# A change to a kernel

A Trainium2 kernel in raw Bass. Each change is traced through the code before it is run; then its result is given, and at the end why.

## The inputs

From the reference program:

~~~python
kernel_name = 'mk_seq_preln_d1_jaxref_r8_8e1583'
~~~

The reference program's inputs, by name, type and shape:

~~~text
L0_attn_x: float32 [16, 256, 128]
L0_attn_Wq: float32 [128, 128]
L0_attn_bq: float32 [128]
L0_attn_Wk: float32 [128, 128]
L0_attn_bk: float32 [128]
L0_attn_Wv: float32 [128, 128]
L0_attn_bv: float32 [128]
L0_attn_Wo: float32 [128, 128]
L0_attn_bo: float32 [128]
L0_ffn_Wg: float32 [128, 8]
L0_ffn_Ws1: float32 [128, 256]
L0_ffn_Ws3: float32 [128, 256]
L0_ffn_Ws2: float32 [256, 128]
L0_ffn_We1: float32 [8, 128, 256]
L0_ffn_We3: float32 [8, 128, 256]
L0_ffn_We2: float32 [8, 256, 128]
~~~

## The kernel

This version passes the check below. Parts that the changes do not touch are left out, as marked.

~~~python
from contextlib import ExitStack
import concourse.bass as bass
from concourse import mybir
ALU = mybir.AluOpType
ACT = mybir.ActivationFunctionType
AX = mybir.AxisListType
F32 = mybir.dt.float32
F32R = mybir.dt.float32r
P = 128
NB = 16
S = 256
D = 128
H = 16
DH = 8
G = 4
J = 4
TT = S // P
NT = NB * TT
F = 256
FH = F // P
NE = 8
NEX = NE + 1
CH = 512
NCH = NB * S // CH
CT = CH // P
KA = 96
KB = 104
NBUF = 3
SCALE = float(DH) ** -0.5
EPS = 1e-5
C_ROPE = 0
C_IDENT = C_ROPE + 2 * S
C_MASK = C_IDENT + P
C_ALL = C_MASK + J
def layer_kernel(nc, x, w_att, b_cols, bv, bo, Wg, w_up, w_down, const, out):
    with ExitStack() as ctx:
        def sb(name, shape, dt=F32):
            return ctx.enter_context(nc.sbuf_tensor(name, shape, dt))
        def sem(name):
            return ctx.enter_context(nc.semaphore(name))
        X = sb("X", [P, NT, D])
        cst = sb("cst", [P, C_ALL])
        wraw = sb("wraw", [P, 6, D])
# ... lines 44 to 46 left out
        stat = sb("stat", [P, TT, 6])
        mv = sb("mv", [P, TT, 2])
        veps = sb("veps", [P, TT])
        rstd = sb("rstd", [P, TT])
        halves = sb("halves", [P, TT])
        stat2 = sb("stat2", [P, TT, 6])
        mv2 = sb("mv2", [P, TT, 2])
        veps2 = sb("veps2", [P, TT])
        rstd2 = sb("rstd2", [P, TT])
        xn = sb("xn", [P, TT, D])
        xn2 = sb("xn2", [P, TT, D])
# ... lines 58 to 60 left out
        HL = sb("HL", [P, 2, 2, S], F32R)
        QK = sb("QK", [P, NBUF, 2, G, S], F32R)
        KZ = sb("KZ", [P, NBUF, G, J, S], F32R)
        VX = sb("VX", [P, NBUF, TT, H, 32])
        MX = sb("MX", [P, TT, H])
        MHL = sb("MHL", [P, TT, G, 2, J], F32R)
        MT = sb("MT", [32, S], F32R)
        PR = sb("PR", [P, 8, TT, S])
        UT = sb("UT", [P, G, S])
# ... lines 70 to 73 left out
        XH = sb("XH", [P, NB * S], F32R)
        XL = sb("XL", [P, NB * S], F32R)
        GE = sb("GE", [P, NT, NE])
        WHL = sb("WHL", [P, NT, 2, NE], F32R)
        WC = sb("WC", [P, CT, 2 * NE])
# ... lines 79 to 82 left out
        UPW, DNW = NEX * 2 * F, NEX * FH * D
# ... lines 84 to 87 left out
        SEL = qk_flat[0:2 * NE, 2 * DNW:2 * DNW + NE * P].rearrange("p (e m) -> p e m", e=NE)
        WT = qk_flat[0:2 * NE, 2 * DNW + NE * P:2 * DNW + NE * P + CH]
# ... lines 90 to 93 left out
        def rtile(n, width=NE):
            return vx_flat[:, n * NT * NE:n * NT * NE + NT * width].rearrange("p (t e) -> p t e", t=NT)
        gate, rank, wsel, wpart = rtile(0), rtile(1), rtile(2), rtile(3)
        beats = vx_flat[:, 4 * NT * NE:12 * NT * NE].rearrange("p (t e j) -> p t e j", t=NT, e=NE)
        wsum, wrec = GE[:, :, 0:1], GE[:, :, 1:2]
        ps = ctx.enter_context(nc.psum_tensor("ps", [P, 8, 512], F32))
        SA, SB, PU, PM = 0, 2, 5, 6
        ld = sem("ld")
        wld = sem("wld")
        xld = sem("xld")
        setup_dve = sem("setup_dve")
        setup_pool = sem("setup_pool")
        ve1 = sem("ve1"); ve2 = sem("ve2"); st1 = sem("st1"); mv1 = sem("mv1"); rs1 = sem("rs1")
        st2 = sem("st2"); mvs2 = sem("mvs2"); rs2 = sem("rs2")
        xn_ok = sem("xn_ok")
        xn2_ok = sem("xn2_ok")
        xt_ok = sem("xt_ok")
        xnT_ok = sem("xnT_ok")
# ... lines 112 to 114 left out
        bo_ok = sem("bo_ok")
# ... lines 116 to 119 left out
        mx_ok = sem("mx_ok")
        mh_ok = sem("mh_ok"); ml_ok = sem("ml_ok")
        mt_ok = sem("mt_ok")
# ... lines 123 to 133 left out
        wo_ok = sem("wo_ok")
        x2_ok = sem("x2_ok")
        xt2_ok = sem("xt2_ok"); xf_ok = sem("xf_ok"); xh_ok = sem("xh_ok"); xl_ok = sem("xl_ok")
# ... lines 137 to 150 left out
        HV = NEX * FH
        G0, U0, Y0, M0 = 0, 2, 4, 5
        rope = cst[:, C_ROPE:C_ROPE + 2 * S].rearrange("p (a t) -> p a t", a=2)
        ident = cst[:, C_IDENT:C_IDENT + P]
        def mask(j):
            return cst[:, C_MASK + j:C_MASK + j + 1]
        x_v = x.rearrange("b (a p) d -> p (b a) d", p=P)
        out_v = out.rearrange("b (a p) d -> p (b a) d", p=P)
        XLOADS = 4
        per_load = NT // XLOADS
        NLD = 6
        STACKS = 3 * G
        def wrow_bank(e):
            return M0 + (e % 2 if e < 3 else (e + 1) % 2)
        def tiles(b):
            return bass.ds(b * TT, TT)
        def stages(i):
            return (0 <= i + 2 < NB, 0 <= i + 1 < NB, 0 <= i < NB, 0 <= i - 1 < NB, 0 <= i - 2 < NB)
        def run(eng, iteration):
            first = NBUF - 1
            turns = (NB - 3 - first) // NBUF
            for i in range(-2, first):
                iteration(i, i % NBUF, stages(i), i)
            with eng.Fori(first, first + (turns - 1) * NBUF + 1, NBUF) as base:
                for r in range(NBUF):
                    iteration(base + r, (first + r) % NBUF, (True,) * 5, first)
            for i in range(first + turns * NBUF, NB + 2):
                iteration(i, i % NBUF, stages(i), i)
        block = ctx.enter_context(nc.Block())
        @block.sync
        def _(sp):
            for n in range(XLOADS):
                part = slice(n * per_load, (n + 1) * per_load)
                sp.dma_start(X[:, part, :], x_v[:, part, :]).then_inc(xld, 16)
            sp.dma_start(wraw[:, :, :], w_att.rearrange("p (n d) -> p n d", n=6)).then_inc(ld, 16)
            sp.dma_start(cst[:, :], const).then_inc(ld, 16)
            sp.dma_start(wg[:, :], Wg).then_inc(ld, 16)
            sp.dma_start(bcol[:, :], b_cols).then_inc(ld, 16)
            for n, b in enumerate((bv, bo)):
                sp.dma_start(brow[:, n, :], b.rearrange("(o d) -> o d", o=1).broadcast_to([P, D])).then_inc(ld, 16)
            sp.dma_start(up_raw[:, :, :], w_up).then_inc(wld, 16)
            sp.dma_start(dn_raw[:, :, :, :], w_down).then_inc(wld, 16)
            def iteration(i, ph, has, _):
                front, _, scores, _, _ = has
                if scores:
                    sp.wait_ge(mts_ok, i + 1)
                    for g in range(G):
                        sp.dma_start(QK[KA:KB, ph, 0, g, :].bitcast(F32), MT[8 * g:8 * g + 8, :].bitcast(F32)).then_inc(sh_ok, 16)
                if front:
                    f, pf = i + 2, (ph + 2) % NBUF
                    sp.wait_ge(lo_ok, f + 1)
                    flat = HL[:, :, :, :].rearrange("p a b t -> p (a b) t")
                    for r, (q, k) in enumerate(((0, 2), (1, 2), (0, 3))):
                        for g in range(G):
                            sp.dma_start(QK[32 * r:32 * r + 32, pf, :, g, :].bitcast(F32),
                                         flat[32 * g:32 * g + 32, q:k + 1:k - q, :].bitcast(F32)).then_inc(qk_ok, 16)
            run(sp, iteration)
            def store(c):
                sp.wait_ge(y_ok, c + 1)
                sp.dma_start(out_v[:, bass.ds(c * CT, CT), :], X[:, bass.ds(c * CT, CT), :]).then_inc(out_ok, 16)
            with sp.Fori(0, NCH, 1) as c:
                store(c)
            sp.wait_ge(out_ok, 16 * NCH)
        @block.gpsimd
        def _(pool):
            pool.memset(VX[:, :, :, :, :], 0.0).then_inc(setup_pool, 1)
            pool.wait_ge(setup_pool, 1)
            pool.memset(VX[:, :, :, :, DH:DH + 1], 1.0).then_inc(setup_pool, 1)
            pool.wait_ge(ld, 16 * NLD)
            pool.wait_ge(setup_dve, NBUF + 1)
            def root(b, v, r, ready, done):
                pool.wait_ge(ready, b + 1)
                pool.tensor_tensor(r[:, :], v[:, :], halves[:, :], op=ALU.pow).then_inc(done, 1)
            root(0, veps, rstd, ve1, rs1)
            def iteration(i, ph, has, _):
                front, _, _, _, gates = has
                if gates:
                    root(i - 2, veps2, rstd2, ve2, rs2)
                if front:
                    f, pf = i + 2, (ph + 2) % NBUF
                    pool.wait_ge(xn_ok, f + 1)
                    pool.tensor_tensor(X[:, tiles(f), :], X[:, tiles(f), :],
                                       brow[:, 1:2, :].broadcast_to([P, TT, D]), op=ALU.add).then_inc(bo_ok, 1)
                    pool.wait_ge(rk_ok, f + 1)
                    pool.wait_ge(rq_ok, f + 1)
                    pool.tensor_tensor(rc[:, :, :], rc[:, :, :], rs[:, :, :], op=ALU.add).then_inc(rot_ok, 1)
                    pool.wait_ge(hi_ok, f + 1)
                    pool.tensor_tensor(HL[:, :, 1, :], rc[:, :, :], HL[:, :, 0, :].bitcast(F32),
                                       op=ALU.subtract).then_inc(lo_ok, 1)
                if gates:
                    t = i - 2
                    pool.wait_ge(xh_ok, t + 1)
                    tok = bass.ds(t * S, S)
                    pool.tensor_tensor(XL[:, tok], xf[:, :], XH[:, tok].bitcast(F32),
                                       op=ALU.subtract).then_inc(xl_ok, 1)
                if front:
                    pool.wait_ge(qk_ok, 16 * STACKS * (f + 1))
                    if not isinstance(i, int) or i + 3 < NB:
                        root(i + 3, veps, rstd, ve1, rs1)
                    for j in range(J):
                        last = pool.tensor_scalar(KZ[:, pf, :, j, :], QK[:, pf, 1, :, :].bitcast(F32),
                                                  mask(j), 1.0, ALU.mult, ALU.mult)
                    last.then_inc(kz_ok, 1)
            run(pool, iteration)
            pool.wait_ge(sb_ok, NB * H)
            for e in range(NEX):
                pool.wait_ge(wh_ok, e + 1)
                pool.tensor_tensor(w_up_part[1][:, e, :], up_raw[:, e, :], w_up_part[0][:, e, :].bitcast(F32),
                                   op=ALU.subtract)
                pool.tensor_tensor(w_dn_part[1][:, e, :, :], dn_raw[:, e, :, :],
                                   w_dn_part[0][:, e, :, :].bitcast(F32), op=ALU.subtract).then_inc(wl_ok, 1)
            def chunk(c):
                for q in range(FH, HV):
                    e = q // FH
                    pool.wait_ge(h_ok, c * HV + q - 1)
                    pool.wait_ge(wb_ok, c * NE + e)
                    pool.wait_ge(si_ok, c * HV + q + 1)
                    pool.tensor_tensor(silw[:, q % 2, :], silu[:, q % 2, :], wrow[:, (e - 1) % 2, :],
                                       op=ALU.mult).then_inc(sw_ok, 1)
            chunk(0)
            with pool.Fori(1, NCH, 1) as c:
                chunk(c)
        @block.scalar
        def _(act):
            def evac_heads(b, half):
                act.wait_ge(pv_ok, b * G + 2 * half + 2)
                if half == 0 and (not isinstance(b, int) or b >= 1):
                    act.wait_ge(un_ok, b * TT)
                act.activation(UT[:, 2 * half:2 * half + 2, :], ps[:, PU, :].rearrange("p (g t) -> p g t", g=2),
                               ACT.Copy).then_inc(ut_ok, 1)
            def iteration(i, ph, has, _):
                front, _, scores, tail, gates = has
                if tail:
                    evac_heads(i - 1, 1)
                if front:
                    f = i + 2
                    act.wait_ge(xt_ok, f + 1)
                    if not isinstance(i, int) or f >= 1:
                        act.wait_ge(v_ok, f)
                    act.activation(xnT[:, :], ps[:, PM + 1, 0:S], ACT.Copy).then_inc(xnT_ok, 1)
                side = []
                def hi_part():
                    f = i + 2
                    act.wait_ge(rot_ok, f + 1)
                    if not isinstance(i, int) or f >= 1:
                        act.wait_ge(qk_ok, 16 * STACKS * f)
                    act.activation(HL[:, :, 0, :], rc[:, :, :], ACT.Copy).then_inc(hi_ok, 1)
                def second_norm():
                    t = i - 2
                    act.wait_ge(xt2_ok, t + 1)
                    if not isinstance(i, int) or t >= 1:
                        act.wait_ge(xl_ok, t)
                    act.activation(xf[:, :], ps[:, PM + 1, 0:S], ACT.Copy).then_inc(xf_ok, 1)
                    act.wait_ge(xf_ok, t + 1)
                    act.activation(XH[:, bass.ds(t * S, S)], xf[:, :], ACT.Copy).then_inc(xh_ok, 1)
                def gate_exp():
                    t = i - 2
                    act.wait_ge(g_ok, t + 1)
                    act.activation(GE[:, tiles(t), :], ps[:, PM, 0:TT * NE].rearrange("p (a e) -> p a e", a=TT),
                                   ACT.Exp, scale=-1.0).then_inc(ge_ok, 1)
                def att_evac():
                    t = i - 1
                    act.wait_ge(at_ok, t + 1)
                    act.activation(attT[:, :], ps[:, PM + 1, 0:S], ACT.Copy).then_inc(atT_ok, 1)
                after = {}
                if front:
                    after[4] = hi_part
                if gates:
                    after[5] = second_norm
                    after[7] = gate_exp
                if tail:
                    after[11] = att_evac
                for h in range(H):
                    if scores:
                        n = i * H + h
                        act.wait_ge(sb_ok, n + 1)
                        if h % G == 0 and (not isinstance(i, int) or H * i + h >= 8):
                            act.wait_ge(pv_ok, i * G + h // G - 1)
                        act.activation(PR[:, h % 8, :, :],
                                       ps[:, SB + (ph + h) % 3, :].rearrange("p (a t) -> p a t", a=TT),
                                       ACT.Exp, scale=SCALE).then_inc(ex_ok, 1)
                        if h == 9:
                            evac_heads(i, 0)
                    if h in after:
                        after[h]()
# ... lines 336 to 344 left out
            def hidden_hi(n, q):
                if not isinstance(n, int) or n >= 3:
                    act.wait_ge(dn_ok, n - 2)
                act.wait_ge(h_ok, n + 1)
                act.activation(hid_part[:, q % 3, 0, :], hid[:, q % 2, :], ACT.Copy).then_inc(hh_ok, 1)
            def sum_out(c):
                if not isinstance(c, int) or c >= 1:
                    act.wait_ge(y_t, c)
                act.wait_ge(dn_ok, c * HV + HV)
                act.activation(yT, ps[:, Y0, :], ACT.Copy).then_inc(yT_ok, 1)
# ... lines 355 to 374 left out
            with act.Fori(1, NCH, 1) as c:
                chunk(c)
            hidden_hi(NCH * HV - 1, HV - 1)
            sum_out(NCH - 1)
        @block.vector
        def _(dve):
            dve.wait_ge(ld, 16 * NLD)
            dve.memset(halves[:, :], -0.5).then_inc(setup_dve, 1)
            for n in range(NBUF):
                dve.memset(QK[KA:P, n, 1, :, :].bitcast(F32), 1.0).then_inc(setup_dve, 1)
            def norm_stats(src, st, s_st):
                for a in range(TT):
                    last = dve.bn_stats(st[:, a, :], src[:, a, :])
                last.then_inc(s_st, 1)
            def norm_mean(b, st, m, v, s_mv, done):
                for a in range(TT):
                    last = dve.bn_aggr(m[:, a, :], st[:, a, :])
                last.then_inc(s_mv, 1)
                dve.wait_ge(s_mv, b + 1)
                dve.tensor_scalar(v[:, :], m[:, :, 1:2].rearrange("p a o -> p (a o)"), EPS, None,
                                  ALU.add).then_inc(done, 1)
            def norm_apply(src, dst, b, m, r, s_rs, done):
                dve.wait_ge(s_rs, b + 1)
                for a in range(TT):
                    last = dve.tensor_scalar(dst[:, a, :], src[:, a, :], m[:, a, 0:1], r[:, a:a + 1],
                                             ALU.subtract, ALU.mult)
                last.then_inc(done, 1)
            def first_apply(f, static):
                if not static:
                    dve.wait_ge(xt_ok, f)
                norm_apply(X[:, tiles(f), :], xn, f, mv, rstd, rs1, xn_ok)
            dve.wait_ge(xld, 16 * XLOADS)
            norm_stats(X[:, tiles(0), :], stat, st1)
            dve.wait_ge(st1, 1)
            norm_mean(0, stat, mv, veps, mv1, ve1)
            first_apply(0, True)
            def iteration(i, ph, has, lowest):
                front, maxima, scores, tail, gates = has
                more = front and (not isinstance(i, int) or i + 3 < NB)
                def reduce(u):
                    if not maxima:
                        return
                    a = i + 1
                    dve.wait_ge(sa_ok, a * H + u + 1)
                    hp, qt = u // 2, u % 2
                    dve.tensor_reduce(MX[:, qt, 2 * hp:2 * hp + 2],
                                      ps[:, SA + u % 2, :].rearrange("p (h k) -> p h k", h=2),
                                      op=ALU.max, axis=AX.X).then_inc(mx_ok, 1)
                def rope_mul(n, wait, bank_, done):
                    f = i + 2
                    dve.wait_ge(wait, f + 1)
                    if n == 0 and (not isinstance(i, int) or f >= 1):
                        dve.wait_ge(lo_ok, f)
                    dve.scalar_tensor_tensor(rc[:, n, :], ps[:, PM + bank_, 0:S], bcol[:, 2 * n:2 * n + 1],
                                             rope[:, 0, :], op0=ALU.add, op1=ALU.mult)
                    dve.scalar_tensor_tensor(rs[:, n, :], ps[:, PM + bank_, S:2 * S], bcol[:, 2 * n + 1:2 * n + 2],
                                             rope[:, 1, :], op0=ALU.add, op1=ALU.mult).then_inc(done, 1)
                def values():
                    f, pf = i + 2, (ph + 2) % NBUF
                    dve.wait_ge(v_ok, f + 1)
                    if not isinstance(i, int) or i >= 1:
                        dve.wait_ge(pv_ok, i * G)
                    dve.tensor_tensor(VX[:, pf, :, :, 0:DH],
                                      ps[:, PM, 0:S].rearrange("p (a h d) -> p a h d", a=TT, h=H),
                                      brow[:, 0:1, :].rearrange("p o (h d) -> p o h d", h=H)
                                      .broadcast_to([P, TT, H, DH]), op=ALU.add).then_inc(vx_ok, 1)
                def normalise(a):
                    t = i - 1
                    bk_ = PM + 1 - a
                    u = ps[:, bk_, :].rearrange("p (h c) -> p h c", h=H)
                    dve.wait_ge(un_ok, t * TT + a + 1)
                    dve.reciprocal(rden[:, a, :], u[:, :, DH:DH + 1].rearrange("p h o -> p (h o)")).then_inc(rd_ok, 1)
                    dve.wait_ge(rd_ok, t * TT + a + 1)
                    if a == 0 and (not isinstance(i, int) or t >= 1):
                        dve.wait_ge(at_ok, t)
                    dve.tensor_tensor(att[:, a, :].rearrange("p (h d) -> p h d", h=H), u[:, :, 0:DH],
                                      rden[:, a, :].rearrange("p (h o) -> p h o", o=1).broadcast_to([P, H, DH]),
                                      op=ALU.mult).then_inc(att_ok, 1)
                if scores:
                    dve.wait_ge(mt_ok, i + 1)
                    if not isinstance(i, int) or i >= 1:
                        dve.wait_ge(sh_ok, 16 * G * i)
                    dve.tensor_copy(MT[:, :], ps[0:32, PM, 0:S]).then_inc(mts_ok, 1)
                reduce(0); reduce(1)
                if front:
                    rope_mul(0, q_ok, 0, rq_ok)
                reduce(2); reduce(3)
                if front:
                    rope_mul(1, k_ok, 1, rk_ok)
                if gates:
                    gt = i - 2
                    if not isinstance(i, int) or gt >= 1:
                        dve.wait_ge(xt2_ok, gt)
                    norm_apply(X[:, tiles(gt), :], xn2, gt, mv2, rstd2, rs2, xn2_ok)
                reduce(4); reduce(5)
                if front:
                    values()
                reduce(6); reduce(7)
                reduce(8)
                if more:
                    norm_stats(X[:, tiles(i + 3), :], stat, st1)
                if tail:
                    normalise(0)
                if more:
                    dve.wait_ge(st1, i + 4)
                reduce(9)
                if more:
                    norm_mean(i + 3, stat, mv, veps, mv1, ve1)
                if tail:
                    normalise(1)
                reduce(10); reduce(11)
                reduce(12); reduce(13)
                if tail:
                    t = i - 1
                    dve.wait_ge(wo_ok, t + 1)
                    dve.wait_ge(bo_ok, t + 1)
                    dve.tensor_tensor(X[:, tiles(t), :], ps[:, PM, 0:S].rearrange("p (a d) -> p a d", a=TT),
                                      X[:, tiles(t), :], op=ALU.add).then_inc(x2_ok, 1)
                    dve.wait_ge(x2_ok, t + 1)
                reduce(14)
                if tail:
                    norm_stats(X[:, tiles(i - 1), :], stat2, st2)
                    dve.wait_ge(st2, i)
                reduce(15)
                if tail:
                    norm_mean(i - 1, stat2, mv2, veps2, mvs2, ve2)
                if more:
                    first_apply(i + 3, False)
                if maxima:
                    a = i + 1
                    dve.wait_ge(mx_ok, a * H + H)
                    if not isinstance(i, int) or a >= 1:
                        dve.wait_ge(mt_ok, a)
                    m = MX[:, :, :].rearrange("p a (g j) -> p a g j", g=G)
                    dve.tensor_scalar(MHL[:, :, :, 0, :], m, -1.0, None, ALU.mult).then_inc(mh_ok, 1)
                    dve.wait_ge(mh_ok, a + 1)
                    for qt in range(TT):
                        last = dve.scalar_tensor_tensor(
                            MHL[:, qt, :, 1, :], m[:, qt, :, :], -1.0, MHL[:, qt, :, 0, :].bitcast(F32),
                            op0=ALU.mult, op1=ALU.subtract)
                    last.then_inc(ml_ok, 1)
            run(dve, iteration)
            steps = [0]
            def step(ins):
                steps[0] += 1
                ins.then_inc(rt, 1)
                dve.wait_ge(rt, steps[0])
            dve.wait_ge(sb_ok, NB * H)
            dve.wait_ge(kz_ok, NB)
            dve.tensor_tensor(SEL, ident[0:2 * NE, 0:NE].rearrange("p (e o) -> p e o", o=1)
                              .broadcast_to([2 * NE, NE, P]),
                              ident[0:2 * NE, NE:2 * NE].rearrange("p (e o) -> p e o", o=1)
                              .broadcast_to([2 * NE, NE, P]), op=ALU.add).then_inc(sel_ok, 1)
            dve.wait_ge(pv_ok, NB * G)
            dve.wait_ge(ge_ok, NB)
# ... lines 530 to 547 left out
            def hidden_lo(n, q):
                dve.wait_ge(hh_ok, n + 1)
                dve.tensor_tensor(hid_part[:, q % 3, 1, :], hid[:, q % 2, :], hid_part[:, q % 3, 0, :].bitcast(F32),
                                  op=ALU.subtract).then_inc(hl_ok, 1)
            def residual(c):
                dve.wait_ge(y_t, c + 1)
                rows = X[:, bass.ds(c * CT, CT), :]
                dve.tensor_tensor(rows, ps[:, M0 + 1, :].rearrange("p (a d) -> p a d", a=CT), rows,
                                  op=ALU.add).then_inc(y_ok, 1)
            def chunk(c):
                dyn = not isinstance(c, int)
# ... lines 559 to 562 left out
                for q in range(HV):
# ... lines 564 to 566 left out
                    if q < FH:
                        dve.wait_ge(si_ok, n + 1)
                        dve.scalar_tensor_tensor(hid[:, q % 2, :], silu[:, q % 2, :], 1.0 / 3.0, ps[:, U0 + q % 2, :],
                                                 op0=ALU.mult, op1=ALU.mult).then_inc(h_ok, 1)
                    else:
                        dve.wait_ge(sw_ok, c * NE * FH + q - FH + 1)
                        dve.tensor_tensor(hid[:, q % 2, :], silw[:, q % 2, :], ps[:, U0 + q % 2, :],
                                          op=ALU.mult).then_inc(h_ok, 1)
                    if q == 0:
                        if dyn or c >= 1:
# ... lines 577 to 587 left out
        def _(pe):
            mm = pe.matmul
            pe.wait_ge(ld, 16 * NLD)
            pe.wait_ge(setup_pool, 2)
            def heads_out(b, pb, g):
                dyn = not isinstance(b, int)
                pe.wait_ge(ex_ok, b * H + 4 * g + 4)
                if g == 0:
                    pe.wait_ge(vx_ok, b + 1)
                    if dyn or b >= 1:
                        pe.wait_ge(ut_ok, b * 2)
                if g == 2:
                    pe.wait_ge(ut_ok, b * 2 + 1)
                for kt in range(TT):
                    for j in range(J):
                        last = mm(ps[32 * j:32 * j + 32, PU, (g % 2) * S:(g % 2 + 1) * S],
                                  VX[:, pb, kt, G * g + j, :], PR[:, (G * g + j) % 8, kt, :],
                                  start=kt == 0, stop=kt == TT - 1)
                last.then_inc(pv_ok, 1)
            def iteration(i, ph, has, _):
# ... lines 608 to 610 left out
                pa = (ph + 1) % NBUF
                def unit(u):
                    if not maxima:
                        return
                    a = i + 1
                    if u == 0:
                        pe.wait_ge(kz_ok, a + 1)
                    n = a * H + u
                    if dyn or n >= 2:
                        pe.wait_ge(mx_ok, n - 1)
                    hp, qt = u // 2, u % 2
                    g, j = hp // 2, 2 * (hp % 2)
                    mm(ps[:, SA + u % 2, :], QK[0:KA, pa, 0, g, qt * P:(qt + 1) * P],
                       KZ[0:KA, pa, g, j:j + 2, :], start=True, stop=True).then_inc(sa_ok, 1)
                def head(h):
                    if not scores:
                        return
                    n = i * H + h
                    if h == 0:
                        pe.wait_ge(sh_ok, (i + 1) * (16 * G))
                    if dyn or n >= 3:
                        pe.wait_ge(ex_ok, n - 2)
                    g, j = h // J, h % J
                    for kt in range(TT):
                        last = mm(ps[:, SB + (ph + h) % 3, kt * S:(kt + 1) * S],
                                  KZ[0:KB, ph, g, j, kt * P:(kt + 1) * P], QK[0:KB, ph, 0, g, :],
                                  start=True, stop=True)
                    last.then_inc(sb_ok, 1)
                def project(n, bank_, done):
                    for s, w in enumerate((wraw[:, 2 * n, :], wraw[:, 2 * n + 1, :])):
                        last = mm(ps[:, PM + bank_, s * S:(s + 1) * S], w, xnT[:, :], start=True, stop=True)
                    last.then_inc(done, 1)
                def back_to_rows(a, bank_):
                    for g in range(G):
                        last = pe.transpose(ps[:, PM + bank_, g * P:(g + 1) * P], UT[:, g, a * P:(a + 1) * P], ident)
                    last.then_inc(un_ok, 1)
                if scores:
                    pe.wait_ge(ml_ok, i + 1)
                    if dyn or i >= 2:
                        pe.wait_ge(x2_ok, i - 1)
                    else:
                        pe.wait_ge(vx_ok, i + 2)
                    for a in range(TT):
                        last = pe.transpose(ps[0:32, PM, a * P:(a + 1) * P],
                                            MHL[:, a, :, :, :].rearrange("p g l j -> p (g l j)").bitcast(F32), ident)
                    last.then_inc(mt_ok, 1)
                if tail:
                    heads_out(t, (ph - 1) % NBUF, 3)
                if front:
                    pe.wait_ge(xn_ok, f + 1)
                    if dyn or i >= 2:
                        pe.wait_ge(atT_ok, i - 1)
                    elif i >= -1:
                        pe.wait_ge(rk_ok, f)
                    for a in range(TT):
                        last = pe.transpose(ps[:, PM + 1, a * P:(a + 1) * P], xn[:, a, :], ident)
                    last.then_inc(xt_ok, 1)
                unit(0); unit(1)
                if front:
                    pe.wait_ge(xnT_ok, f + 1)
                    if scores:
                        pe.wait_ge(mts_ok, i + 1)
                    elif i == -1:
                        pe.wait_ge(vx_ok, f)
                    project(0, 0, q_ok)
                unit(2); unit(3)
                head(0)
                if front:
                    project(1, 1, k_ok)
                head(1)
                unit(4); unit(5)
                head(2)
                if front:
                    pe.wait_ge(rq_ok, f + 1)
                    for a in range(TT):
                        last = mm(ps[:, PM, a * P:(a + 1) * P], xnT[:, a * P:(a + 1) * P], wraw[:, 4, :],
                                  start=True, stop=True)
                    last.then_inc(v_ok, 1)
                head(3); head(4)
                unit(6); unit(7)
                if gates:
                    pe.wait_ge(xn2_ok, gt + 1)
                    if front:
                        pe.wait_ge(rk_ok, f + 1)
                    else:
                        pe.wait_ge(atT_ok, i - 1)
                    for a in range(TT):
                        last = pe.transpose(ps[:, PM + 1, a * P:(a + 1) * P], xn2[:, a, :], ident)
                    last.then_inc(xt2_ok, 1)
                head(5)
                if scores:
                    heads_out(i, ph, 0)
                head(6)
                if gates:
                    pe.wait_ge(xf_ok, gt + 1)
                    if front:
                        pe.wait_ge(vx_ok, f + 1)
                    elif scores:
                        pe.wait_ge(mts_ok, i + 1)
                    else:
                        pe.wait_ge(x2_ok, i - 1)
                    for a in range(TT):
                        last = mm(ps[:, PM, a * NE:(a + 1) * NE], xf[:, a * P:(a + 1) * P], wg[:, :],
                                  start=True, stop=True)
                    last.then_inc(g_ok, 1)
                head(7)
                unit(8)
                if tail:
                    pe.wait_ge(ut_ok, t * 2 + 2)
                    if gates:
                        pe.wait_ge(xf_ok, gt + 1)
                    elif front:
                        pe.wait_ge(rk_ok, f + 1)
                    back_to_rows(0, 1)
                head(8)
                unit(9)
                if tail:
                    if gates:
                        pe.wait_ge(ge_ok, gt + 1)
                    elif front:
                        pe.wait_ge(vx_ok, f + 1)
                    back_to_rows(1, 0)
                head(9)
                if scores:
                    heads_out(i, ph, 1)
                unit(10); unit(11)
                head(10); head(11)
                if tail:
                    pe.wait_ge(att_ok, t * TT + TT)
                    for a in range(TT):
                        last = pe.transpose(ps[:, PM + 1, a * P:(a + 1) * P], att[:, a, :], ident)
                    last.then_inc(at_ok, 1)
                unit(12); unit(13)
                head(12); head(13)
                if scores:
                    heads_out(i, ph, 2)
                if tail:
                    pe.wait_ge(atT_ok, t + 1)
                    for a in range(TT):
                        last = mm(ps[:, PM, a * P:(a + 1) * P], attT[:, a * P:(a + 1) * P], wraw[:, 5, :],
                                  start=True, stop=True)
                    last.then_inc(wo_ok, 1)
                unit(14); unit(15)
                head(14); head(15)
            run(pe, iteration)
            pe.wait_ge(sel_ok, 1)
            pe.wait_ge(xl_ok, NB)
            pe.wait_ge(ge_ok, NB)
            pe.wait_ge(ut_ok, NB * 2)
            def up(c, q):
                dyn = not isinstance(c, int)
                n = c * HV + q
                e, v = q // FH, q % FH
# ... lines 764 to 773 left out
            def down(c, q):
                e, v = q // FH, q % FH
                if q == 0 and (not isinstance(c, int) or c >= 1):
                    pe.wait_ge(yT_ok, c)
                pe.wait_ge(hl_ok, c * HV + q + 1)
                for k, (l, m) in enumerate(((0, 0), (0, 1), (1, 0))):
                    last = mm(ps[:, Y0, :], w_dn_part[l][:, e, v, :], hid_part[:, q % 3, m, :],
                              start=q == 0 and k == 0, stop=q == HV - 1 and k == 2)
                last.then_inc(dn_ok, 1)
            def sum_rows(c):
                pe.wait_ge(yT_ok, c + 1)
                for a in range(CT):
                    last = pe.transpose(ps[:, M0 + 1, a * P:(a + 1) * P], yT[:, a * P:(a + 1) * P], ident)
                last.then_inc(y_t, 1)
# ... lines 788 to 841 left out
def kernel(L0_attn_x, L0_attn_Wq, L0_attn_bq, L0_attn_Wk, L0_attn_bk, L0_attn_Wv, L0_attn_bv, L0_attn_Wo, L0_attn_bo,
# ... lines 843 to 846 left out
    def swapped(a):
        a = np.asarray(a)
        return a.reshape(a.shape[:-1] + (a.shape[-1] // 2, 2))[..., ::-1].reshape(a.shape)
    w_att = np.concatenate([np.asarray(L0_attn_Wq), swapped(L0_attn_Wq), np.asarray(L0_attn_Wk),
                            swapped(L0_attn_Wk), np.asarray(L0_attn_Wv), np.asarray(L0_attn_Wo)], axis=1)
# ... lines 852 to 859 left out
    for name, a in (("x", L0_attn_x), ("w_att", w_att), ("b_cols", b_cols), ("bv", L0_attn_bv), ("bo", L0_attn_bo),
# ... lines 861 to 863 left out
        args.append(nc.dram_tensor(f"in_{name}", a.shape, mybir.dt.from_np(a.dtype), kind="ExternalInput").ap())
    args.append(nc.dram_tensor("out_0", (NB, S, D), F32, kind="ExternalOutput").ap())
# ... lines 866 to 869 left out
~~~

## The check

Each version is built for the chip and then run in the instruction-level simulator with its race detector on. The run must end, and the outputs must be finite and agree with the reference within bounds. A version can fail by a data race, a semaphore race, a deadlock, NaN or inf, wrong values, a read of memory that it has not written, or a refusal by the build. The simulator fills memory that was never written with NaN and refuses most reads of bytes that still belong to an earlier tile.

## Change 1, to the kernel above

~~~diff
--- before.py
+++ after.py
@@ -156,8 +156,7 @@
             return cst[:, C_MASK + j:C_MASK + j + 1]
         x_v = x.rearrange("b (a p) d -> p (b a) d", p=P)
         out_v = out.rearrange("b (a p) d -> p (b a) d", p=P)
-        XLOADS = 4
-        per_load = NT // XLOADS
+        XLOADS = (0, 2, 4, 16, NT)
         NLD = 6
         STACKS = 3 * G
         def wrow_bank(e):
@@ -179,11 +178,11 @@
         block = ctx.enter_context(nc.Block())
         @block.sync
         def _(sp):
-            for n in range(XLOADS):
-                part = slice(n * per_load, (n + 1) * per_load)
-                sp.dma_start(X[:, part, :], x_v[:, part, :]).then_inc(xld, 16)
-            sp.dma_start(wraw[:, :, :], w_att.rearrange("p (n d) -> p n d", n=6)).then_inc(ld, 16)
-            sp.dma_start(cst[:, :], const).then_inc(ld, 16)
+            for n, (lo, hi) in enumerate(zip(XLOADS, XLOADS[1:])):
+                sp.dma_start(X[:, lo:hi, :], x_v[:, lo:hi, :]).then_inc(xld, 16)
+                if n == 0:
+                    sp.dma_start(cst[:, :], const).then_inc(ld, 16)
+                    sp.dma_start(wraw[:, :, :], w_att.rearrange("p (n d) -> p n d", n=6)).then_inc(ld, 16)
             sp.dma_start(wg[:, :], Wg).then_inc(ld, 16)
             sp.dma_start(bcol[:, :], b_cols).then_inc(ld, 16)
             for n, b in enumerate((bv, bo)):
@@ -216,12 +215,12 @@
             pool.memset(VX[:, :, :, :, :], 0.0).then_inc(setup_pool, 1)
             pool.wait_ge(setup_pool, 1)
             pool.memset(VX[:, :, :, :, DH:DH + 1], 1.0).then_inc(setup_pool, 1)
-            pool.wait_ge(ld, 16 * NLD)
             pool.wait_ge(setup_dve, NBUF + 1)
             def root(b, v, r, ready, done):
                 pool.wait_ge(ready, b + 1)
                 pool.tensor_tensor(r[:, :], v[:, :], halves[:, :], op=ALU.pow).then_inc(done, 1)
             root(0, veps, rstd, ve1, rs1)
+            pool.wait_ge(ld, 16 * NLD)
             def iteration(i, ph, has, _):
                 front, _, _, _, gates = has
                 if gates:
@@ -314,9 +313,9 @@
                     act.activation(attT[:, :], ps[:, PM + 1, 0:S], ACT.Copy).then_inc(atT_ok, 1)
                 after = {}
                 if front:
-                    after[4] = hi_part
+                    after[2] = hi_part
                 if gates:
-                    after[5] = second_norm
+                    after[3] = second_norm
                     after[7] = gate_exp
                 if tail:
                     after[11] = att_evac
@@ -378,7 +377,6 @@
             sum_out(NCH - 1)
         @block.vector
         def _(dve):
-            dve.wait_ge(ld, 16 * NLD)
             dve.memset(halves[:, :], -0.5).then_inc(setup_dve, 1)
             for n in range(NBUF):
                 dve.memset(QK[KA:P, n, 1, :, :].bitcast(F32), 1.0).then_inc(setup_dve, 1)
@@ -403,11 +401,12 @@
                 if not static:
                     dve.wait_ge(xt_ok, f)
                 norm_apply(X[:, tiles(f), :], xn, f, mv, rstd, rs1, xn_ok)
-            dve.wait_ge(xld, 16 * XLOADS)
+            dve.wait_ge(xld, 16)
             norm_stats(X[:, tiles(0), :], stat, st1)
             dve.wait_ge(st1, 1)
             norm_mean(0, stat, mv, veps, mv1, ve1)
             first_apply(0, True)
+            dve.wait_ge(ld, 16 * NLD)
             def iteration(i, ph, has, lowest):
                 front, maxima, scores, tail, gates = has
                 more = front and (not isinstance(i, int) or i + 3 < NB)
@@ -450,69 +449,82 @@
                     dve.tensor_tensor(att[:, a, :].rearrange("p (h d) -> p h d", h=H), u[:, :, 0:DH],
                                       rden[:, a, :].rearrange("p (h o) -> p h o", o=1).broadcast_to([P, H, DH]),
                                       op=ALU.mult).then_inc(att_ok, 1)
+                def second_apply():
+                    if not gates:
+                        return
+                    gt = i - 2
+                    if not isinstance(i, int) or gt >= 1:
+                        dve.wait_ge(xt2_ok, gt)
+                    norm_apply(X[:, tiles(gt), :], xn2, gt, mv2, rstd2, rs2, xn2_ok)
+                def residual():
+                    t = i - 1
+                    dve.wait_ge(wo_ok, t + 1)
+                    dve.wait_ge(bo_ok, t + 1)
+                    dve.tensor_tensor(X[:, tiles(t), :], ps[:, PM, 0:S].rearrange("p (a d) -> p a d", a=TT),
+                                      X[:, tiles(t), :], op=ALU.add).then_inc(x2_ok, 1)
+                def split_maxima():
+                    a = i + 1
+                    if tail:
+                        dve.wait_ge(x2_ok, i)
+                    if maxima:
+                        dve.wait_ge(mx_ok, a * H + H)
+                        if not isinstance(i, int) or a >= 1:
+                            dve.wait_ge(mt_ok, a)
+                        m = MX[:, :, :].rearrange("p a (g j) -> p a g j", g=G)
+                        dve.tensor_scalar(MHL[:, :, :, 0, :], m, -1.0, None, ALU.mult).then_inc(mh_ok, 1)
+                        dve.wait_ge(mh_ok, a + 1)
+                        for qt in range(TT):
+                            last = dve.scalar_tensor_tensor(
+                                MHL[:, qt, :, 1, :], m[:, qt, :, :], -1.0, MHL[:, qt, :, 0, :].bitcast(F32),
+                                op0=ALU.mult, op1=ALU.subtract)
+                        last.then_inc(ml_ok, 1)
+                if gates:
+                    dve.wait_ge(st2, i - 1)
                 if scores:
                     dve.wait_ge(mt_ok, i + 1)
                     if not isinstance(i, int) or i >= 1:
                         dve.wait_ge(sh_ok, 16 * G * i)
                     dve.tensor_copy(MT[:, :], ps[0:32, PM, 0:S]).then_inc(mts_ok, 1)
+                if gates:
+                    norm_mean(i - 2, stat2, mv2, veps2, mvs2, ve2)
                 reduce(0); reduce(1)
+                second_apply()
+                reduce(2)
                 if front:
                     rope_mul(0, q_ok, 0, rq_ok)
-                reduce(2); reduce(3)
+                reduce(3)
                 if front:
                     rope_mul(1, k_ok, 1, rk_ok)
-                if gates:
-                    gt = i - 2
-                    if not isinstance(i, int) or gt >= 1:
-                        dve.wait_ge(xt2_ok, gt)
-                    norm_apply(X[:, tiles(gt), :], xn2, gt, mv2, rstd2, rs2, xn2_ok)
-                reduce(4); reduce(5)
+                reduce(4)
                 if front:
                     values()
-                reduce(6); reduce(7)
+                reduce(5)
+                if more:
+                    if isinstance(i, int) and i < 0:
+                        dve.wait_ge(xld, 32 if i == -2 else 16 * (len(XLOADS) - 1))
+                    norm_stats(X[:, tiles(i + 3), :], stat, st1)
+                    dve.wait_ge(st1, i + 4)
+                reduce(6)
+                if more:
+                    norm_mean(i + 3, stat, mv, veps, mv1, ve1)
+                reduce(7)
                 reduce(8)
-                if more:
-                    norm_stats(X[:, tiles(i + 3), :], stat, st1)
                 if tail:
                     normalise(0)
-                if more:
-                    dve.wait_ge(st1, i + 4)
                 reduce(9)
-                if more:
-                    norm_mean(i + 3, stat, mv, veps, mv1, ve1)
                 if tail:
                     normalise(1)
-                reduce(10); reduce(11)
+                reduce(10)
+                reduce(11)
+                if more:
+                    first_apply(i + 3, False)
                 reduce(12); reduce(13)
                 if tail:
-                    t = i - 1
-                    dve.wait_ge(wo_ok, t + 1)
-                    dve.wait_ge(bo_ok, t + 1)
-                    dve.tensor_tensor(X[:, tiles(t), :], ps[:, PM, 0:S].rearrange("p (a d) -> p a d", a=TT),
-                                      X[:, tiles(t), :], op=ALU.add).then_inc(x2_ok, 1)
-                    dve.wait_ge(x2_ok, t + 1)
-                reduce(14)
+                    residual()
+                reduce(14); reduce(15)
+                split_maxima()
                 if tail:
                     norm_stats(X[:, tiles(i - 1), :], stat2, st2)
-                    dve.wait_ge(st2, i)
-                reduce(15)
-                if tail:
-                    norm_mean(i - 1, stat2, mv2, veps2, mvs2, ve2)
-                if more:
-                    first_apply(i + 3, False)
-                if maxima:
-                    a = i + 1
-                    dve.wait_ge(mx_ok, a * H + H)
-                    if not isinstance(i, int) or a >= 1:
-                        dve.wait_ge(mt_ok, a)
-                    m = MX[:, :, :].rearrange("p a (g j) -> p a g j", g=G)
-                    dve.tensor_scalar(MHL[:, :, :, 0, :], m, -1.0, None, ALU.mult).then_inc(mh_ok, 1)
-                    dve.wait_ge(mh_ok, a + 1)
-                    for qt in range(TT):
-                        last = dve.scalar_tensor_tensor(
-                            MHL[:, qt, :, 1, :], m[:, qt, :, :], -1.0, MHL[:, qt, :, 0, :].bitcast(F32),
-                            op0=ALU.mult, op1=ALU.subtract)
-                    last.then_inc(ml_ok, 1)
             run(dve, iteration)
             steps = [0]
             def step(ins):
@@ -644,7 +656,9 @@
                     for g in range(G):
                         last = pe.transpose(ps[:, PM + bank_, g * P:(g + 1) * P], UT[:, g, a * P:(a + 1) * P], ident)
                     last.then_inc(un_ok, 1)
-                if scores:
+                def maxima_rows():
+                    if not scores:
+                        return
                     pe.wait_ge(ml_ok, i + 1)
                     if dyn or i >= 2:
                         pe.wait_ge(x2_ok, i - 1)
@@ -654,9 +668,9 @@
                         last = pe.transpose(ps[0:32, PM, a * P:(a + 1) * P],
                                             MHL[:, a, :, :, :].rearrange("p g l j -> p (g l j)").bitcast(F32), ident)
                     last.then_inc(mt_ok, 1)
-                if tail:
-                    heads_out(t, (ph - 1) % NBUF, 3)
-                if front:
+                def front_tokens():
+                    if not front:
+                        return
                     pe.wait_ge(xn_ok, f + 1)
                     if dyn or i >= 2:
                         pe.wait_ge(atT_ok, i - 1)
@@ -665,30 +679,29 @@
                     for a in range(TT):
                         last = pe.transpose(ps[:, PM + 1, a * P:(a + 1) * P], xn[:, a, :], ident)
                     last.then_inc(xt_ok, 1)
-                unit(0); unit(1)
-                if front:
+                def queries():
+                    if not front:
+                        return
                     pe.wait_ge(xnT_ok, f + 1)
                     if scores:
                         pe.wait_ge(mts_ok, i + 1)
                     elif i == -1:
                         pe.wait_ge(vx_ok, f)
                     project(0, 0, q_ok)
-                unit(2); unit(3)
-                head(0)
-                if front:
-                    project(1, 1, k_ok)
-                head(1)
-                unit(4); unit(5)
-                head(2)
-                if front:
+                def keys():
+                    if front:
+                        project(1, 1, k_ok)
+                def values():
+                    if not front:
+                        return
                     pe.wait_ge(rq_ok, f + 1)
                     for a in range(TT):
                         last = mm(ps[:, PM, a * P:(a + 1) * P], xnT[:, a * P:(a + 1) * P], wraw[:, 4, :],
                                   start=True, stop=True)
                     last.then_inc(v_ok, 1)
-                head(3); head(4)
-                unit(6); unit(7)
-                if gates:
+                def second_tokens():
+                    if not gates:
+                        return
                     pe.wait_ge(xn2_ok, gt + 1)
                     if front:
                         pe.wait_ge(rk_ok, f + 1)
@@ -697,11 +710,9 @@
                     for a in range(TT):
                         last = pe.transpose(ps[:, PM + 1, a * P:(a + 1) * P], xn2[:, a, :], ident)
                     last.then_inc(xt2_ok, 1)
-                head(5)
-                if scores:
-                    heads_out(i, ph, 0)
-                head(6)
-                if gates:
+                def gate_logits():
+                    if not gates:
+                        return
                     pe.wait_ge(xf_ok, gt + 1)
                     if front:
                         pe.wait_ge(vx_ok, f + 1)
@@ -713,45 +724,60 @@
                         last = mm(ps[:, PM, a * NE:(a + 1) * NE], xf[:, a * P:(a + 1) * P], wg[:, :],
                                   start=True, stop=True)
                     last.then_inc(g_ok, 1)
-                head(7)
-                unit(8)
-                if tail:
+                def rows_0():
+                    if not tail:
+                        return
                     pe.wait_ge(ut_ok, t * 2 + 2)
                     if gates:
                         pe.wait_ge(xf_ok, gt + 1)
                     elif front:
                         pe.wait_ge(rk_ok, f + 1)
                     back_to_rows(0, 1)
-                head(8)
-                unit(9)
-                if tail:
+                def rows_1():
+                    if not tail:
+                        return
                     if gates:
                         pe.wait_ge(ge_ok, gt + 1)
                     elif front:
                         pe.wait_ge(vx_ok, f + 1)
                     back_to_rows(1, 0)
-                head(9)
-                if scores:
-                    heads_out(i, ph, 1)
-                unit(10); unit(11)
-                head(10); head(11)
-                if tail:
+                def attention_T():
+                    if not tail:
+                        return
                     pe.wait_ge(att_ok, t * TT + TT)
                     for a in range(TT):
                         last = pe.transpose(ps[:, PM + 1, a * P:(a + 1) * P], att[:, a, :], ident)
                     last.then_inc(at_ok, 1)
-                unit(12); unit(13)
-                head(12); head(13)
-                if scores:
-                    heads_out(i, ph, 2)
-                if tail:
+                def output():
+                    if not tail:
+                        return
                     pe.wait_ge(atT_ok, t + 1)
                     for a in range(TT):
                         last = mm(ps[:, PM, a * P:(a + 1) * P], attT[:, a * P:(a + 1) * P], wraw[:, 5, :],
                                   start=True, stop=True)
                     last.then_inc(wo_ok, 1)
-                unit(14); unit(15)
-                head(14); head(15)
+                def heads(g):
+                    if scores:
+                        heads_out(i, ph, g)
+                maxima_rows()
+                unit(0)
+                if tail:
+                    heads_out(t, (ph - 1) % NBUF, 3)
+                unit(1); front_tokens()
+                unit(2); queries()
+                unit(3); keys()
+                unit(4); head(0); head(1); values()
+                unit(5); head(2); head(3)
+                unit(6); second_tokens(); head(4); head(5)
+                unit(7); heads(0); head(6)
+                unit(8); gate_logits(); head(7); rows_0()
+                unit(9); head(8); head(9); rows_1()
+                unit(10); heads(1)
+                unit(11); head(10); head(11); attention_T()
+                unit(12); head(12); output()
+                unit(13); heads(2)
+                unit(14); head(13)
+                unit(15); head(14); head(15)
             run(pe, iteration)
             pe.wait_ge(sel_ok, 1)
             pe.wait_ge(xl_ok, NB)
~~~

### Trace

1. The diff, in order.
- `XLOADS` becomes `(0, 2, 4, 16, NT)`: X is loaded in column slices 0:2, 2:4, 4:16, 16:32. `cst` and `wraw` go between the first two. Semaphores `xld`, `ld`.
- Pool: `ld` wait moves after `root(0, ...)`.
- ScalarE: `hi_part` moves from head 4 to 2, `second_norm` from 5 to 3.
- DVE prologue: `ld` wait moves after `first_apply(0, True)`; the `xld` wait falls from 64 to 16.
- DVE iteration: `second_apply`, `residual` and `split_maxima` become functions. Second mean moves to the next iteration; first stats, mean and apply move earlier. New `xld` waits 32 and 64. Touches `stat2`, `mv2`, `veps2`, `xn`, `MHL`, `MT`.
- PE iteration: same pieces, new order; banks PM=6, PM+1=7, PU=5, SA 0-1, SB 2-4.

2. Slices: 0:2 is token tile 0, 2:4 is tile 1, 4:16 and 16:32 are the rest; 32 columns in all, none missed. `len(XLOADS) - 1` = 4, so the last wait is 64. The shapes agree on both sides.

3. Operands before `ld`. `root(0)` reads `veps` and `halves`; `halves` is behind `setup_dve` = 4. `norm_stats`, `norm_mean` and the first apply read X, `stat`, `mv`, `rstd`, none of them under `ld`. `bcol`, `rope` and `brow` are read after the moved waits. Closed.

4. Moved second mean. Can `stat2` be read early? At i=1, `norm_stats(X[:, tiles(0)])` raises `st2` to 1; at i=2, `dve.wait_ge(st2, i - 1)` wants 1. At i=17 it wants 16, the total from i=1..16. `norm_mean(i - 2, ...)` waits `mvs2` at i-1, and raises `ve2` to i-1, which Pool's `root(i - 2)` expects. `veps2` is overwritten only after the previous `second_apply` waited on `rs2`. Closed.

5. The removed `dve.wait_ge(x2_ok, t + 1)`: `split_maxima` has `if tail: dve.wait_ge(x2_ok, i)`, the same value as t+1=i, ahead of `norm_stats(... stat2 ...)`, also at i=15 and 16 where `maxima` is false. Closed.

6. `first_apply(i + 3)` after reduce 11: can it block PE? It wants `xt_ok` i+3, given by `front_tokens` of the same iteration, and `rs1` i+4. Pool's root follows `qk_ok` for f=i+2, hence `lo_ok`, `hi_ok` (after head 2) and `xh_ok` (after head 3). `xh_ok` follows `second_tokens`, which PE issues after unit 6 and head 3; unit 6 wants reduce 4. `ve1` comes from the mean after reduce 6. Nothing in that chain depends on reduce 12. No cycle.

7. Bank 7 in a middle trip, i=5: `front_tokens` waits `atT_ok` 4; `queries` waits `xnT_ok` 8 before `keys` overwrites; `second_tokens` waits `rk_ok` 8; `rows_0` waits `xf_ok` 4; `attention_T` waits `att_ok` 10. Bank 6: `maxima_rows` waits `x2_ok` 4, `queries` `mts_ok` 6, `values` `rq_ok` 8, `gate_logits` `vx_ok` 8, `rows_1` `ge_ok` 4, `output` `atT_ok` 5. Each matrix write follows the previous reader.

8. Heads. Head n waits `ex_ok` n-2, so bank `SB + (ph + h) % 3` is free. `heads(1)` needs exps 4..7; head 9 is issued before it, and ScalarE's half-0 evacuation after exp 9 waits `pv_ok` i*4+2. `heads(2)` needs exp 11; the attention evacuation after exp 11 needs `attention_T`, which stands ahead. PR slots: exp 8 waits `pv_ok` i*4+1, from `heads(0)`; exp 12 waits i*4+2. `heads_out(t, ..., 3)` behind `unit(0)` needs `kz_ok` i+2, given by Pool at the end of iteration i-1. No cycle.

9. Slot reuse: `KZ` and `QK` at `pf` are those of block i-1. The DMA writing them follows `lo_ok`, then `rot_ok`, then `rq_ok`, then `queries`, which PE issues after heads 14 and 15 of block i-1. The Trainium skill's tensor page states that matmuls complete in program order. `VX[pf]` waits `pv_ok` i*4. Drained trips: i=16 has tail and gates, i=17 gates only; `gate_logits` waits `x2_ok` 16 there, reached by the tail of i=16. Closed.

10. The `xld` waits. The queue issues four `sp.dma_start(X[:, lo:hi, :], ...).then_inc(xld, 16)` with no wait between them. DVE does `dve.wait_ge(xld, 16)` and reads `X[:, tiles(0), :]`. Must those 16 come from the first load? The DMA page of the Trainium skill says the increment consists of up to 16 separate +1 writes from engines that finish independently, completion is not FIFO per issuing engine, and two DMAs in flight sharing one semaphore can meet an intermediate threshold together. With 12 increments from load 0 and 4 from load 1, the value is 16 while four engines' partitions of columns 0:2 may be unwritten. `cst` and `wraw` between the loads are on `ld` and no one waits for them there.

11. Does anything else order load 0 before bn_stats? The removed `dve.wait_ge(ld, 16 * NLD)` now follows the prologue. Nothing printed does. At i=-2 the wait is 32, behind the moved `dve.wait_ge(ld, 16 * NLD)`. At i=-1 the value 64 is the total and is unambiguous. The version before waited only for the total 64; its other DMA waits (`ld` 96, `wld` 32, `qk_ok` 192 a block, `sh_ok` 64 a block, `out_ok` 128) are totals of everything issued so far. This partial threshold is a new kind of wait here.

12. Weighing: the reordered pipeline closes at every place traced. The fault is in the load prologue: the threshold 16 on `xld` can be met by increments of different loads, none ordered with the wait. A detector that follows which increments can meet a wait should report it at that wait, ahead of any wrong value. If same-queue DMAs are treated as completing in order, the version should pass, with that first X read as its riskiest access. Unseen parts of `chunk` and the constants are not changed. The forecast is a semaphore race.

Verdict before the run: it fails with a semaphore race (chance of passing: 34 in 100).

### Result

The version failed with a semaphore race.

~~~text
SemaphoreRace: DVE (I-1918) waits for semaphore $102 xld >= 16, which can be met by SP (I-52) (incremented it to 16) and also by SP (I-57) (incremented it to 64): on hardware the wait may pass after either.
~~~

## Trying a fix

Steps 10 and 11 found this fault. The message is the wait `xld >= 16` on DVE, with SP's I-52 raising `xld` to 16 and I-57 to 64. A semaphore for each load mends it.

~~~diff
--- before.py
+++ after.py
@@ -101,5 +101,5 @@
         ld = sem("ld")
         wld = sem("wld")
-        xld = sem("xld")
+        xld = [sem(f"xld{n}") for n in range(4)]
         setup_dve = sem("setup_dve")
         setup_pool = sem("setup_pool")
@@ -180,5 +180,5 @@
         def _(sp):
             for n, (lo, hi) in enumerate(zip(XLOADS, XLOADS[1:])):
-                sp.dma_start(X[:, lo:hi, :], x_v[:, lo:hi, :]).then_inc(xld, 16)
+                sp.dma_start(X[:, lo:hi, :], x_v[:, lo:hi, :]).then_inc(xld[n], 16)
                 if n == 0:
                     sp.dma_start(cst[:, :], const).then_inc(ld, 16)
@@ -402,5 +402,5 @@
                     dve.wait_ge(xt_ok, f)
                 norm_apply(X[:, tiles(f), :], xn, f, mv, rstd, rs1, xn_ok)
-            dve.wait_ge(xld, 16)
+            dve.wait_ge(xld[0], 16)
             norm_stats(X[:, tiles(0), :], stat, st1)
             dve.wait_ge(st1, 1)
@@ -502,5 +502,6 @@
                 if more:
                     if isinstance(i, int) and i < 0:
-                        dve.wait_ge(xld, 32 if i == -2 else 16 * (len(XLOADS) - 1))
+                        for loaded in (xld[1:2] if i == -2 else xld[2:]):
+                            dve.wait_ge(loaded, 16)
                     norm_stats(X[:, tiles(i + 3), :], stat, st1)
                     dve.wait_ge(st1, i + 4)
~~~

Each load raises its own semaphore once by 16, so every wait names the full count of one DMA. Tile 0 waits for load 0, tile 1 for load 1, and tile 2 onward for loads 2 and 3. The split adds three semaphores, likely well inside the 256. The main risk is a fault in the reordered pipeline that the early stop hid; steps 4 to 9 found none, so a pass is expected. Chance of passing: 87 in 100.

The patched version passed the check.

The run confirms that the four-way split of `xld` clears the race and that the reordered pipeline meets no other fault in the check; the patched version was not run on a chip. The patch cures the fault: each of these waits now counts one load. It keeps the early start on tile 0 and gives up no part of the change. The forecast's semaphore count rested partly on left-out lines, and the build accepted it.

## Why change 1 failed

The deciding rule is on the Trainium skill's DMA page: each engine that takes part adds its own share to the semaphore, and completion is not FIFO per issuing engine. A count of 16 over loads in flight together therefore names no load. Before the change DVE waited for `16 * XLOADS` = 64, the total of all four. A chip is exposed: that page reports stale partitions measured on trn2 from this pattern. This kernel on a chip: not run.

The trace in hindsight. The forecast was right, and steps 10 and 11 decided it. Step 9 is false in one detail: the DMA behind `lo_ok` writes only `QK`, while `KZ` is written by Pool's `pool.tensor_scalar(KZ[:, pf, :, j, :], ...)` behind `qk_ok`. That wait follows the same DMA, so the step's conclusion holds. Steps 7 and 9 rest on PE's left-out definitions of `f`, `t` and `gt` and take them as in the other engines. The result settles the doubt in step 12 about "same-queue DMAs": for this wait the checker does not treat their increments of `xld` as landing in order. The pass of the patched version agrees with the conclusions of steps 3 to 9 on the reordered pipeline, as far as the simulator goes.

To carry over. When a wait for the total of several DMAs on one semaphore is lowered to a partial count so that work can start early, check whether a later DMA on that semaphore may be in flight before the counted ones have landed; if so, the count does not identify which load landed. A later DMA that is ordered after the wait, or after the increments that the wait counts, does no harm.
